# A change to a kernel

A Trainium2 kernel in raw Bass. Each change is traced through the code before it is run; then its result is given, and at the end why.

## The inputs

From the reference program:

~~~python
kernel_name = 'mk_xattn_ffn_d1_seqx_r8_f024b9'
~~~

The reference program's inputs, by name, type and shape:

~~~text
x: float32 [8, 256, 256]
ctx_512: float32 [8, 64, 64]
L0_xattn_Wq: float32 [256, 256]
L0_xattn_Wkv_expand: float32 [512, 64]
L0_xattn_Wout: float32 [256, 256]
L0_ffn_w1: float32 [1024, 256]
L0_ffn_g1: float32 [256]
L0_ffn_w2: float32 [1024, 256]
L0_ffn_g2: float32 [256]
L0_ffn_w3: float32 [256, 1024]
L0_ffn_g3: float32 [1024]
~~~

## The kernel

This version passes the check below. Parts that the changes do not touch are left out, as marked.

~~~python
import concourse.bass as bass
from concourse import mybir
from contextlib import ExitStack
fp32 = mybir.dt.float32
bf16 = mybir.dt.bfloat16
i16 = mybir.dt.int16
fp16 = mybir.dt.float16
ALU = mybir.AluOpType
ACT = mybir.ActivationFunctionType
AX = mybir.AxisListType
P = 128
ROUND = 1.5 * 2.0 ** 23
HALF_STEP = 2.0 ** -24
MASKED = -1.0e35
CLIP = 1e-4
def need(engine, semaphore, value):
    if value > 0:
        engine.wait_ge(semaphore, value)
def build_program(nc, x_d, xT_d, ctxT_d, wqT_d, wkvT_d, woutT_d, w1T_d, g1_d, w2T_d, g2_d, w3T_d, g3_d, out_d):
    B, S, D = x_d.shape
    L = ctxT_d.shape[0]
    SK = ctxT_d.shape[1] // (2 * B)
    H = w1T_d.shape[1]
    NH = 16
    HD = D // NH
    TB = S // P
    DC = D // P
    HC = H // P
    HPC = NH // DC
    PR = HPC // 2
    BD = TB * D
    NT = B * TB
    WN = H * D // P
    stack = ExitStack()
    with stack:
        def sb(name, shape, dt=fp32):
            return stack.enter_context(nc.sbuf_tensor(name, shape, dt))
        def bank(name, columns=512):
            return stack.enter_context(nc.psum_tensor(name, [P, columns], fp32))
        def sem(name):
            return stack.enter_context(nc.semaphore(name))
        x_sb = sb("x_sb", [P, NT * D])
        xT = sb("xT", [P, DC, NT * P])
        wq_in = sb("wq_in", [P, DC, D])
        wqT = sb("wqT", [P, DC, D])
        woutT = sb("woutT", [P, DC, D])
        wkvT = sb("wkvT", [L, 2 * D])
        ctxT = sb("ctxT", [L, B, 2, SK])
        w_in = sb("w_in", [P, 3 * WN])
        g12 = sb("g12", [P, 2, D])
        g3b = sb("g3b", [P, H])
        ident = sb("ident", [P, P])
        ident_h = sb("ident_h", [P, P], bf16)
        ident_s = sb("ident_s", [P, P], bf16)
        ones = sb("ones", [P, P])
        mean_w = sb("mean_w", [P, P])
        mask_h = sb("mask_h", [P, HPC, SK], bf16)
        mask_s = sb("mask_s", [P, HPC, SK], bf16)
        head_of = sb("head_of", [P, HPC])
        head_in = sb("head_in", [P, PR])
        row_sel = sb("row_sel", [P, HPC])
        neg_sel = sb("neg_sel", [P, HPC, SK], bf16)
        key_half = sb("key_half", [P, 2])
        kT = sb("kT", [P, DC, B * SK])
        v_all = sb("v_all", [P, B, D])
        k_diag = sb("k_diag", [P, 2, DC, PR, SK])
        v_pair = sb("v_pair", [P, 2, 2 * PR, 2, HD])
        neg_half = sb("neg_half", [P, TB])
        ln_bn = sb("ln_bn", [P, B, TB, 6])
        ln_mv = sb("ln_mv", [P, B, TB, 2])
        ln_ve = sb("ln_ve", [P, B, TB])
        ln_rstd = sb("ln_rstd", [P, B, TB])
        qT = sb("qT", [P, DC, S])
        max_part = sb("max_part", [P, 2 * TB, 4, HPC])
        maxT = sb("maxT", [P, P], bf16)
        probs = sb("probs", [P, TB, NH * SK])
        half_sum = sb("half_sum", [P, TB, NH, SK // 2])
        row_sum = sb("row_sum", [P, TB, NH])
        recip = sb("recip", [P, TB, NH])
        recip_w = sb("recip_w", [P, TB, D])
        probsT = sb("probsT", [P, 2 * PR, S])
        recipT = sb("recipT", [P, DC, S])
        attnT = sb("attnT", [P, DC, S])
        abs_sum = sb("abs_sum", [P, 3])
        w_s = sb("w_s", [P, 3])
# ... lines 86 to 106 left out
        q_x = sb("q_x", [P, TB, 2, D], fp16)
        xqT = sb("xqT", [P, NT, 2 * DC, P], fp16)
        gate = w_in[:, 0:2 * H].rearrange("p (t h) -> p t h", t=2)
        c_h = w_in[:, 2 * H:4 * H].rearrange("p (t h) -> p t h", t=2)
# ... lines 111 to 125 left out
        wide = bank("wide", 2048)
# ... lines 127 to 130 left out
        GROUPS = ((0, 1), (1, 2), (2, 4), (4, 8))
        x_in = [sem(f"x_in{i}") for i in range(len(GROUPS))]
        xT_in = [sem(f"xT_in{i}") for i in range(len(GROUPS))]
        def group(b):
            return next(i for i, (first, end) in enumerate(GROUPS) if first <= b < end)
# ... lines 136 to 138 left out
        ones_set, warm_set, mean_set, ident_set, mask_set, sel_in_set, small_set, const_set = map(sem, (
            "ones_set", "warm_set", "mean_set", "ident_set", "mask_set", "sel_in_set", "small_set", "const_set"))
# ... lines 141 to 144 left out
        q_done, qT_ready, kp_ready, kp0_ready, vp_ready = map(sem, (
            "q_done", "qT_ready", "kp_ready", "kp0_ready", "vp_ready"))
        scores_done, max_ready, shifted, probs_ready, half_ready, sums_ready, recip_ready, recip_wide = map(sem, (
            "scores_done", "max_ready", "shifted", "probs_ready", "half_ready", "sums_ready", "recip_ready",
            "recip_wide"))
# ... lines 150 to 169 left out
        stored = (sem("stored_even"), sem("stored_odd"))
        def top_half(ap):
            return ap.bitcast(bf16).rearrange("p (n two) -> p n two", two=2)[:, :, 1]
        def live(b):
            return 0 <= b < B
        def live_tile(T):
            return 0 <= T < NT
        def last_tile(T):
            return T == NT - 1
        def x_tile(b, t):
            return x_sb[:, b * BD + t * D:b * BD + (t + 1) * D]
        with nc.Block() as block:
            @block.sync
            def _(sp):
                def load_x(i):
                    first, end = GROUPS[i]
                    sp.dma_start(x_sb[:, first * BD:end * BD].rearrange("p (n d) -> p n d", d=D),
                                 x_d[first:end].rearrange("b (t p) d -> p (b t) d", p=P)).then_inc(x_in[i], 16)
                def load_xT(i):
                    first, end = GROUPS[i]
                    sp.dma_start(xT[:, :, first * S:end * S],
                                 xT_d[:, first * S:end * S].rearrange("(c p) n -> p c n", p=P)).then_inc(xT_in[i], 16)
                def load_w(i, w):
                    sp.dma_start(w_in[:, i * WN:(i + 1) * WN].rearrange("p (c h) -> p c h", h=w.shape[1]),
                                 w.rearrange("(c p) h -> p c h", p=P)).then_inc(w_ld[i], 16)
# ... lines 195 to 213 left out
                def tokens_T(b):
                    need(sp, qx_ready, 2 * b + 2)
                    sp.dma_start_transpose(xqT[:, b * TB:(b + 1) * TB, :, :].rearrange("p t n k -> p (t n) k"),
                                           q_x[:].rearrange("p t w d -> p (t w d)")).then_inc(xqT_landed[b % 2], 16)
                def hidden_T(T, t):
                    sp.wait_ge(qh_ready, T + 1)
                    need(sp, down_done, T - 1)
                    sp.dma_start_transpose(hT[:, t, :, :], q_h[:, t, :]).then_inc(hT_landed[t], 16)
                def store(T, t):
                    sp.wait_ge(y_ready, T + 1)
                    sp.dma_start(out_d.rearrange("b s d -> (b s) d")[T * P:(T + 1) * P, :],
                                 y[:, t, :]).then_inc(stored[t], 16)
# ... lines 226 to 239 left out
            def _(pool):
                g = nc.gpsimd
                g.memset(ones[:], 1.0).then_inc(warm_set, 1)
                g.memset(mean_w[:], float(HD) ** -0.5 / D).then_inc(mean_set, 1)
                g.memset(ident[:], 1.0).then_inc(ones_set, 1)
                g.memset(ident_h[:], 1.0).then_inc(ones_set, 1)
                g.memset(ident_s[:], 1.0).then_inc(ones_set, 1)
                g.memset(mask_h[:], 0.0).then_inc(ones_set, 1)
                g.memset(mask_s[:], 0.0).then_inc(ones_set, 1)
                g.memset(head_of[:], 1.0).then_inc(ones_set, 1)
                g.memset(key_half[:], 1.0).then_inc(ones_set, 1)
                g.memset(neg_half[:], -0.5)
                g.memset(max_part[:], 0.0).then_inc(small_set, 1)
                pool.wait_ge(ones_set, 7)
                g.affine_select(out=head_of[:], in_=head_of[:], compare_op=ALU.is_ge, fill=0.0, base=0,
                                pattern=[[-HD, HPC]], channel_multiplier=1).then_inc(ones_set, 1)
                pool.wait_ge(ones_set, 8)
                g.affine_select(out=head_of[:], in_=head_of[:], compare_op=ALU.is_ge, fill=0.0, base=HD - 1,
                                pattern=[[HD, HPC]], channel_multiplier=-1).then_inc(ones_set, 1)
                g.affine_select(out=ident[:], in_=ident[:], compare_op=ALU.is_equal, fill=0.0, base=0,
                                pattern=[[-1, P]], channel_multiplier=1).then_inc(ident_set, 1)
                pool.wait_ge(ones_set, 9)
                g.tensor_tensor(out=head_in[:], in0=head_of[:, 0:PR], in1=head_of[:, PR:HPC],
                                op=ALU.add).then_inc(sel_in_set, 1)
                g.affine_select(out=ident_h[:], in_=ident_h[:], compare_op=ALU.is_equal, fill=0.0, base=0,
                                pattern=[[-1, P]], channel_multiplier=1).then_inc(mask_set, 1)
                g.affine_select(out=ident_s[:], in_=ident_s[:], compare_op=ALU.is_equal, fill=0.0, base=-SK,
                                pattern=[[-1, P]], channel_multiplier=1).then_inc(mask_set, 1)
                g.affine_select(out=mask_h[:], in_=mask_h[:], compare_op=ALU.is_ge, fill=MASKED, base=0,
                                pattern=[[0, HPC], [-1, SK]], channel_multiplier=1).then_inc(mask_set, 1)
                g.affine_select(out=mask_s[:], in_=mask_s[:], compare_op=ALU.is_ge, fill=MASKED, base=-SK,
                                pattern=[[0, HPC], [-1, SK]], channel_multiplier=1).then_inc(mask_set, 1)
                g.affine_select(out=key_half[:, 0:1], in_=key_half[:, 0:1], compare_op=ALU.is_ge, fill=0.0,
                                base=SK - 1, pattern=[[0, 1]], channel_multiplier=-1)
                g.affine_select(out=key_half[:, 1:2], in_=key_half[:, 1:2], compare_op=ALU.is_ge, fill=0.0,
                                base=-SK, pattern=[[0, 1]], channel_multiplier=1).then_inc(small_set, 1)
                def keys(b):
                    need(pool, scores_done, 2 * (b - 1))
                    n = 1 if b == 0 else DC
                    g.tensor_tensor(
                        out=k_diag[:, b % 2, 0:n, :, :],
                        in0=kT[:, 0:n, b * SK:(b + 1) * SK].unsqueeze(2).to_broadcast([P, n, PR, SK]),
                        in1=head_in[:].unsqueeze(1).unsqueeze(3).to_broadcast([P, n, PR, SK]),
                        op=ALU.mult).then_inc(kp_ready, 1)
                def values(b):
                    if b < 4:
                        need(pool, v_ready, b // 2 + 1)
                    else:
                        need(pool, v_rest, b // 2 - 1)
                    need(pool, pv_done, b - 1)
                    g.tensor_tensor(
                        out=v_pair[:, b % 2, :, :, :], in0=v_all[:, b, :].rearrange("p (n h d) -> p n h d", h=2, d=HD),
                        in1=key_half[:].unsqueeze(1).unsqueeze(3).to_broadcast([P, 2 * PR, 2, HD]),
                        op=ALU.mult).then_inc(vp_ready, 1)
                def norm(b, n):
                    need(pool, stats_done, b + n)
                    g.tensor_scalar(ln_ve[:, b:b + n, :], ln_mv[:, b:b + n, :, 1], 1e-5, None, ALU.add).then_inc(ve_done, n)
                    need(pool, ve_done, b + n)
                    g.tensor_tensor(out=ln_rstd[:, b:b + n, :], in0=ln_ve[:, b:b + n, :],
                                    in1=neg_half[:].unsqueeze(1).to_broadcast([P, n, TB]),
                                    op=ALU.pow).then_inc(rstd_done, n)
                def half_sums(b):
                    need(pool, sums_ready, b)
                    for t in range(TB):
                        need(pool, probs_ready, 2 * b + t + 1)
                        e = probs[:, t, :].rearrange("p (n h k) -> p n h k", h=2, k=SK // 2)
                        last = g.tensor_tensor(out=half_sum[:, t, :, :], in0=e[:, :, 0, :], in1=e[:, :, 1, :],
                                               op=ALU.add)
                    last.then_inc(half_ready, 1)
                def factor(b):
                    need(pool, b_stats, b + 1)
                    g.tensor_scalar(fb_ve[:, b, :], fb_mv[:, b, :, 1], 1.0 + 1e-8, 1e-13, ALU.mult,
                                    ALU.add).then_inc(b_ve, 1)
                    need(pool, b_ve, b + 1)
                    g.tensor_tensor(out=fb_a[:, b, :], in0=fb_ve[:, b, :], in1=neg_half[:], op=ALU.pow).then_inc(b_a, 1)
                    need(pool, b_a, b + 1)
                    g.tensor_scalar(fb_127a[:, b, :], fb_a[:, b, :], 127 * HALF_STEP, None, ALU.mult).then_inc(b_127a, 1)
                def token_scales(b):
                    need(pool, u_max_ready, b + 1)
                    g.tensor_tensor(out=um_x[:, b, :, :], in0=u_max[:, b, :, :],
                                    in1=fb_a[:, b, :].unsqueeze(2).to_broadcast([P, TB, 2]),
                                    op=ALU.mult).then_inc(um_scaled, 1)
                    need(pool, um_scaled, b + 1)
                    g.tensor_scalar(m_x[:, b, :, :], um_x[:, b, :, :], CLIP, None, ALU.max).then_inc(mx_ready, 1)
                def token_quant_scales(b):
                    need(pool, b_127a, b + 1)
                    need(pool, rmx_ready, b + 1)
                    g.tensor_tensor(out=qs_x[:, b, :, :], in0=rm_x[:, b, :, :],
                                    in1=fb_127a[:, b, :].unsqueeze(2).to_broadcast([P, TB, 2]),
                                    op=ALU.mult).then_inc(qsx_ready, 1)
                def product_scales(b, n):
                    need(pool, mx_ready, b + n)
                    some = slice(b, b + n)
                    g.tensor_tensor(out=dq_x[:, some, :, :].rearrange("p b t w -> p (b t) w"),
                                    in0=m_x[:, some, :, :].rearrange("p b t w -> p (b t) w"),
                                    in1=w_ath[:, 0:2].unsqueeze(1).to_broadcast([P, n * TB, 2]),
                                    op=ALU.mult).then_inc(dqx_ready, n)
                    need(pool, dqx_ready, b + n)
# ... lines 338 to 346 left out
                def step(instruction):
                    steps[0] += 1
                    instruction.then_inc(ws_step, 1)
                    pool.wait_ge(ws_step, steps[0])
                sq, poly, log, diff, small = (w_tmp[:, n, :] for n in range(5))
                def series():
                    pool.wait_ge(ws_ready, 1)
                    step(g.tensor_tensor(out=sq, in0=w_s[:], in1=w_s[:], op=ALU.mult))
                    step(g.tensor_scalar(poly, sq, 1.0 / 13, 1.0 / 11, ALU.mult, ALU.add))
                    for n in (9, 7, 5, 3, 1):
                        step(g.tensor_tensor(out=poly, in0=poly, in1=sq, op=ALU.mult))
                        step(g.tensor_scalar(poly, poly, 1.0 / n, None, ALU.add))
                    step(g.tensor_tensor(out=poly, in0=poly, in1=w_s[:], op=ALU.mult))
# ... lines 360 to 372 left out
                def ternary(i):
                    need(pool, tanh_ready, i + 1)
                    pool.dma_start(wT[:, i * WN:(i + 1) * WN], w_int[:, i % 2, :]).then_inc(tern_ld[i], 16)
# ... lines 376 to 414 left out
                def gained(T, t):
                    need(pool, hh_ready, T + 1)
                    need(pool, qh_ready, T - 1)
                    g.tensor_tensor(out=c_h[:, t, :], in0=hh[:, t, :], in1=g3b[:], op=ALU.mult).then_inc(c_ready, 1)
                def scales(T, t, b):
                    now = slice(t, t + 1)
                    need(pool, sq_ready, T + 1)
                    g.tensor_scalar(ms_h[:, now], sum_sq[:, now], 1e-8, None, ALU.add).then_inc(ms_ready, 1)
                    need(pool, ms_ready, T + 1)
                    g.tensor_tensor(out=r_h[:, now], in0=ms_h[:, now], in1=neg_half[:, 0:1],
                                    op=ALU.pow).then_inc(r_ready, 1)
                    need(pool, r_ready, T + 1)
                    need(pool, boundx_ready, b + 1)
                    need(pool, dqh_ready, T - 1)
                    g.tensor_tensor(out=bound_h[:, t, :], in0=r_h[:, now].to_broadcast([P, 2]), in1=bound_x[:, b, t, :],
                                    op=ALU.mult).then_inc(bound_ready, 1)
                pool.wait_ge(g3_ld, 16)
                token_quant_scales(5)
                factor(6)
                for T in range(NT):
# ... lines 435 to 448 left out
                    scales(T, t, b)
            @block.tensor
            def _(pe):
                def transpose(out, in_, n=P):
                    return nc.tensor.matmul(out, in_, ident[0:n, 0:n], is_transpose=True, start=True, stop=True)
                def keep_warm(n):
                    for _ in range(n):
                        nc.tensor.matmul(wide[:, 512:512 + P], ones[:], ones[:], start=True, stop=True)
                def value_of(b):
                    nc.tensor.matmul(value_banks[b // 2][:, b % 2 * D:(b % 2 + 1) * D], ctxT[:, b, :, :],
                                     wkvT[:, D:2 * D], start=True, stop=True).then_inc(v_done, 1)
                def keys_rest(c, bank_):
                    nc.tensor.matmul(bank_[:, 0:(B - 2) * SK], wkvT[:, c * P:(c + 1) * P],
                                     ctxT[:, 2:B, 0, :], start=True, stop=True).then_inc(kT_done, 1)
                def query(b, oc):
                    if oc == 0:
                        pe.wait_ge(xT_in[group(b)], 16)
                        need(pe, qT_ready, b)
                    for kc in range(DC):
                        last = nc.tensor.matmul(bank5[:, oc * S:(oc + 1) * S], wqT[:, kc, oc * P:(oc + 1) * P],
                                                xT[:, kc, b * S:(b + 1) * S], start=(kc == 0), stop=(kc == DC - 1))
                    last.then_inc(q_done, 1)
                def scores(b):
                    need(pe, probs_ready, 2 * b)
                    for h, (to_token, mask) in enumerate(((ident_h, mask_h), (ident_s, mask_s))):
                        rows = slice(h * SK, (h + 1) * SK)
                        nc.tensor.matmul(wide[:, h * 512:(h + 1) * 512], to_token[rows, :], mask[rows, :, :],
                                         start=True, stop=True)
                    need(pe, qT_ready, b + 1)
                    need(pe, kp_ready, b + 1)
                    if b == 0:
                        pe.wait_ge(kp0_ready, 1)
                    for t in range(TB):
                        for c in range(DC):
                            for h in range(2):
                                rows = slice(h * SK, (h + 1) * SK)
                                n = (t * 2 + h) * 512 + c * PR * SK
                                last = nc.tensor.matmul(wide[:, n:n + PR * SK], qT[rows, c, t * P:(t + 1) * P],
                                                        k_diag[rows, b % 2, c, :, :], start=(t == 1 and c == 0),
                                                        stop=True, skip_group_check=True)
                        last.then_inc(scores_done, 1)
                def maxima_T(b):
                    need(pe, parts_ready, b + 1)
                    need(pe, qT_ready, b + 1)
                    parts = max_part[:].rearrange("p i q n -> p (i q n)")
                    nc.tensor.matmul((bank5 if b else bank6)[:].bitcast(bf16)[:, 0:P], top_half(parts), ident_h[:],
                                     is_transpose=True, start=True, stop=True).then_inc(maxT_done, 1)
                def subtract_maxima(b):
                    need(pe, maxT_ready, b + 1)
                    for i in range(4):
                        rows = slice(32 * i, 32 * i + 32)
                        last = nc.tensor.matmul(wide[:, i * 512:(i + 1) * 512], maxT[rows, :], neg_sel[rows, :, :],
                                                start=False, stop=True, skip_group_check=True)
                    last.then_inc(shifted, 1)
                def recip_T(b):
                    need(pe, recip_wide, b + 1)
                    need(pe, pT_ready, 4 * b + 3)
                    for c in range(DC):
                        for t in range(TB):
                            last = transpose(bank4[:, c * S + t * P:c * S + (t + 1) * P], recip_w[:, t, c * P:(c + 1) * P])
                    last.then_inc(rT_done, 1)
                def probs_T(b, t):
                    need(pe, probs_ready, 2 * b + t + 1)
                    for c in range(2):
                        if (t, c) == (1, 0):
                            need(pe, res_done, b)
                        if (t, c) == (1, 1):
                            need(pe, pT_ready, 4 * b + 1)
                        for i in range(PR):
                            n = c * PR + i
                            last = transpose(probs_banks[2 * t + c][:, i * P:(i + 1) * P],
                                             probs[:, t, n * P:(n + 1) * P])
                        last.then_inc(pT_done, 1)
                def weigh(b):
                    need(pe, pT_ready, 4 * b + 4)
                    need(pe, vp_ready, b + 1)
                    need(pe, rT_ready, b + 1)
                    for c in range(DC):
                        for r in range(PR):
                            last = nc.tensor.matmul(bank4[32 * r:32 * r + 32, c * S:(c + 1) * S],
                                                    v_pair[:, b % 2, c * PR + r, :, :], probsT[:, c * PR + r, :],
                                                    start=True, stop=True)
                    last.then_inc(pv_done, 1)
                def project(b):
                    need(pe, attnT_ready, b + 1)
                    for t in range(TB):
                        for c in range(DC):
                            last = nc.tensor.matmul(bank4[:, t * D:(t + 1) * D], attnT[:, c, t * P:(t + 1) * P],
                                                    woutT[:, c, :], start=(c == 0), stop=(c == DC - 1))
                    last.then_inc(wo_done, 1)
                pe.wait_ge(warm_set, 1)
                keep_warm(8)
                pe.wait_ge(mean_set, 1)
                pe.wait_ge(wq_ld, 16)
                for kc in range(DC):
                    last = nc.tensor.matmul(wide[:, 0:D], mean_w[:], wq_in[:, kc, :], start=(kc == 0),
                                            stop=(kc == DC - 1))
                last.then_inc(mean_done, 1)
                keep_warm(4)
                pe.wait_ge(wkv_ld, 16)
# ... lines 549 to 579 left out
                def iteration(j):
# ... lines 581 to 600 left out
                    if j == 2:
                        pe.wait_ge(abs_done, 3)
                        nc.tensor.matmul(bank6[:, 0:3], ones[:], abs_sum[:], start=True, stop=True).then_inc(wsum_done, 1)
                    project(j)
                for j in range(B - 1):
                    iteration(j)
                def up(T, w):
# ... lines 608 to 612 left out
                    for n in range(H // 512):
                        for c in range(DC):
                            cols = w * WN + c * H + n * 512
                            last = nc.tensor.matmul(wide[:, (w * 2 + n) * 512:(w * 2 + n + 1) * 512],
                                                    xqT[:, T, w * DC + c, :], wT[:, cols:cols + 512],
                                                    start=(c == 0), stop=(c == DC - 1))
                    last.then_inc((up1_done, up2_done)[w], 1)
                def down(T, t):
                    need(pe, hT_landed[t], 16 * (T // TB + 1))
                    if T == 0:
                        need(pe, res_done, B)
                    need(pe, y_ready, T - 1)
                    w_cols = wT[:, 2 * WN:3 * WN].rearrange("p (n o) -> p n o", o=D)
                    for n in range(HC):
                        last = nc.tensor.matmul(down_banks[t][:, 0:D], hT[:, t, n, :], w_cols[:, n, :],
                                                start=(n == 0), stop=(n == HC - 1))
                    last.then_inc(down_done, 1)
                for i in range(3):
                    pe.wait_ge(tern_ld[i], 16)
# ... lines 632 to 650 left out
            def _(act):
                a = nc.scalar
                def query_copy(b):
                    need(act, q_done, DC * (b + 1))
                    need(act, scores_done, 2 * b)
                    a.copy(qT[:].rearrange("p c s -> p (c s)"), bank5[:]).then_inc(qT_ready, 1)
                def probs_T_copy(b, t):
                    for c in range(2):
                        need(act, pT_done, 4 * b + 2 * t + c + 1)
                        a.copy(probsT[:, c * PR:(c + 1) * PR, t * P:(t + 1) * P],
                               probs_banks[2 * t + c][:].rearrange("p (n s) -> p n s", s=P)).then_inc(pT_ready, 1)
                def recip_widen(b):
                    need(act, recip_ready, b + 1)
                    need(act, rT_done, b)
                    a.copy(recip_w[:].rearrange("p t (n d) -> p (t n) d", d=HD),
                           recip[:].rearrange("p t n -> p (t n)").unsqueeze(2).to_broadcast(
                               [P, TB * NH, HD])).then_inc(recip_wide, 1)
                def recip_T_copy(b):
                    need(act, rT_done, b + 1)
                    a.copy(recipT[:].rearrange("p c s -> p (c s)"), bank4[:]).then_inc(rT_ready, 1)
                def exponentials(b):
                    need(act, shifted, b + 1)
                    need(act, rstd_done, b + 1)
                    need(act, half_ready, b)
                    for t in range(TB):
                        need(act, pT_done, 4 * b - 2 + 2 * t)
                        a.activation(probs[:, t, :], wide[:, t * 1024:(t + 1) * 1024], ACT.Exp,
                                     scale=ln_rstd[:, b, t:t + 1]).then_inc(probs_ready, 1)
                def abs_sums(i):
                    act.wait_ge(w_ld[i], 16)
                    a.activation(wT[:, i * WN:(i + 1) * WN], w_in[:, i * WN:(i + 1) * WN], ACT.Abs,
                                 accum_out=abs_sum[:, i:i + 1]).then_inc(abs_done, 1)
                def weight_tanh(i):
                    act.wait_ge(inv_ready, 1)
                    if i == 2:
                        act.wait_ge(tern_ld[0], 16)
                    a.activation(w_int[:, i % 2, :], w_in[:, i * WN:(i + 1) * WN], ACT.Tanh,
                                 scale=w_inv[:, i:i + 1]).then_inc(tanh_ready, 1)
                def quantise(b):
                    need(act, qsx_ready, b + 1)
                    if b:
                        act.wait_ge(xqT_landed[(b - 1) % 2], 16 * ((b - 1) // 2 + 1))
                    for t in range(TB):
                        for w in range(2):
                            last = a.activation(q_x[:, t, w, :], u[:, b % 2, t, w, :], ACT.Identity,
                                                scale=qs_x[:, b, t, w:w + 1])
                        last.then_inc(qx_ready, 1)
                act.dma_start(wq_in[:], wqT_d.rearrange("(c p) o -> p c o", p=P)).then_inc(wq_ld, 16)
                act.dma_start(xT[:, :, 0:S], xT_d[:, 0:S].rearrange("(c p) n -> p c n", p=P)).then_inc(xT_in[0], 16)
                act.wait_ge(kT_done, 2)
                a.copy(kT[:, 1, 0:2 * SK], wide[:, 1536:1536 + 2 * SK]).then_inc(kT1_set, 1)
                query_copy(0)
                act.wait_ge(sel_sum, 1)
                a.activation(neg_sel[:], row_sel[:].unsqueeze(2).to_broadcast([P, HPC, SK]), ACT.Copy,
                             scale=-1.0).then_inc(sel_ready, 1)
                query_copy(1)
                exponentials(0)
                act.wait_ge(kT_done, 4)
                a.copy(kT[:, 1, 2 * SK:B * SK], bank7[:, 0:(B - 2) * SK]).then_inc(kT3_set, 1)
                for b in (4, 6):
                    act.wait_ge(v_done, b + 2)
# ... lines 712 to 714 left out
                def iteration(j):
# ... lines 716 to 730 left out
                    if j == 5:
                        act.wait_ge(ws_ready, 1)
                        a.activation(w_ln[:, 0, :], w_s[:], ACT.Ln, bias=1.0, scale=1.0).then_inc(ln_out, 1)
                        a.activation(w_ln[:, 1, :], w_s[:], ACT.Ln, bias=1.0, scale=-1.0).then_inc(ln_out, 1)
                        a.activation(warm_exp[:], ln_rstd[:, 0, 0:1], ACT.Exp)
                for j in range(B - 1):
                    iteration(j)
                def silu(T, t, b):
                    need(act, up1_done, T + 1)
                    need(act, dqx_ready, b + 1)
                    if T == 0:
                        act.wait_ge(tanh_ready, 3)
                    need(act, hh_ready, T - 1)
                    a.activation(gate[:, t, :], wide[:, 0:H], ACT.Silu,
                                 scale=dq_x[:, b, t, 0:1]).then_inc(gate_ready, 1)
                def square(T, t, b):
                    need(act, hh_ready, T + 1)
                    need(act, rootx_ready, b + 1)
                    a.activation(sq_junk[:, t, :], hh[:, t, :], ACT.Square, scale=root_x[:, b, t, 1:2],
                                 accum_out=sum_sq[:, t:t + 1]).then_inc(sq_ready, 1)
                def quantise_hidden(T, t):
                    need(act, qsh_ready, T + 1)
                    need(act, hT_landed[t], 16 * (T // TB))
                    a.activation(q_h[:, t, :], c_h[:, t, :], ACT.Identity,
                                 scale=qs_h[:, t:t + 1]).then_inc(qh_ready, 1)
# ... lines 756 to 763 left out
                for T in range(NT + 1):
                    t = T % TB
                    if T > 0 and live_tile(T + 1):
                        silu(T + 1, 1 - t, (T + 1) // TB)
                    if T > 0 and live_tile(T):
                        square(T, t, T // TB)
                    if T == 3:
                        quantise(6)
                    if T == 5:
                        quantise(7)
                    if live_tile(T - 1):
                        quantise_hidden(T - 1, 1 - t)
            @block.vector
            def _(dve):
                v = nc.vector
                def measure(b):
                    dve.wait_ge(x_in[group(b)], 16)
                    for t in range(TB):
                        v.bn_stats(ln_bn[:, b, t, :], x_tile(b, t)).then_inc(bn_done, 1)
                def aggregate(b):
                    need(dve, bn_done, 2 * b + 2)
                    for t in range(TB):
                        last = v.bn_aggr(ln_mv[:, b, t, :], ln_bn[:, b, t, :])
                    last.then_inc(stats_done, 1)
                def by_head(ap, t):
                    return ap[:].rearrange("p (t n k) -> p t n k", t=TB, k=SK)[:, t, :, :]
                def top_halves(q):
                    return top_half(max_part[:].rearrange("p i q n -> p (i q n)")).rearrange(
                        "p (i q n) -> p i q n", i=2 * TB, q=4)[:, :, q, :]
                def maximum(b, t):
                    need(dve, scores_done, 2 * b + t + 1)
                    need(dve, maxT_done, b)
                    v.tensor_reduce(out=max_part[:, 2 * t:2 * t + 2, 0, :],
                                    in_=by_head(wide, t).rearrange("p (g n) k -> p g n k", g=2), op=ALU.max,
                                    axis=AX.X).then_inc(max_ready, 1)
                def split_maxima(b):
                    need(dve, max_ready, 2 * b + 2)
                    v.tensor_tensor(max_part[:, :, 1, :], max_part[:, :, 0, :], top_halves(0),
                                    ALU.subtract).then_inc(rest_ready, 1)
                    need(dve, rest_ready, b + 1)
                    v.tensor_tensor(max_part[:, :, 2, :], max_part[:, :, 1, :], top_halves(1),
                                    ALU.subtract).then_inc(parts_ready, 1)
                def maxima_T_copy(b):
                    need(dve, maxT_done, b + 1)
                    need(dve, shifted, b)
                    v.tensor_copy(maxT[:].bitcast(fp32), (bank5 if b else bank6)[:, 0:P // 2]).then_inc(maxT_ready, 1)
                def sums(b):
                    need(dve, half_ready, b + 1)
                    v.tensor_reduce(out=row_sum[:], in_=half_sum[:], op=ALU.add, axis=AX.X).then_inc(sums_ready, 1)
                    need(dve, sums_ready, b + 1)
                    need(dve, recip_wide, b)
                    v.reciprocal(recip[:], row_sum[:]).then_inc(recip_ready, 1)
                def divide(b):
                    need(dve, pv_done, b + 1)
                    need(dve, rT_ready, b + 1)
                    v.tensor_tensor(attnT[:].rearrange("p c s -> p (c s)"), bank4[:],
                                    recipT[:].rearrange("p c s -> p (c s)"), ALU.mult).then_inc(attnT_ready, 1)
                def residual(b):
                    need(dve, wo_done, b + 1)
                    cols = slice(b * BD, (b + 1) * BD)
                    v.tensor_tensor(x_sb[:, cols], bank4[:], x_sb[:, cols], ALU.add).then_inc(res_done, 1)
                def measure_sum(b):
                    need(dve, res_done, b + 1)
                    for t in range(TB):
                        v.bn_stats(fb_bn[:, b, t, :], x_tile(b, t)).then_inc(b_bn, 1)
                def aggregate_sum(b):
                    need(dve, b_bn, 2 * b + 2)
                    for t in range(TB):
                        last = v.bn_aggr(fb_mv[:, b, t, :], fb_bn[:, b, t, :])
                    last.then_inc(b_stats, 1)
                def centre_gain(b):
                    need(dve, b_stats, b + 1)
                    need(dve, qx_ready, 2 * (b - 1))
                    for t in range(TB):
                        last = v.scalar_tensor_tensor(
                            out=u[:, b % 2, t, :, :], in0=x_tile(b, t).unsqueeze(1).to_broadcast([P, 2, D]),
                            scalar=fb_mv[:, b, t, 0:1], in1=g12[:], op0=ALU.subtract, op1=ALU.mult)
                    last.then_inc(u_ready, 1)
                def token_max(b):
                    need(dve, u_ready, b + 1)
                    v.tensor_reduce(out=u_max[:, b, :, :], in_=u[:, b % 2, :, :, :], op=ALU.max, axis=AX.X,
                                    apply_absolute_value=True).then_inc(u_max_ready, 1)
                def token_recip(b):
                    need(dve, mx_ready, b + 1)
                    v.reciprocal(rm_x[:, b, :, :], m_x[:, b, :, :]).then_inc(rmx_ready, 1)
                def weight_means():
                    dve.wait_ge(wsum_done, 1)
                    v.tensor_scalar(w_inv[:], bank6[:, 0:3], 1.0 / (H * D), 1e-8, ALU.mult, ALU.add).then_inc(winv_sum, 1)
                    v.tensor_scalar(w_s[:], bank6[:, 0:3], 1.0 / (H * D), None, ALU.mult).then_inc(ws_ready, 1)
                    dve.wait_ge(winv_sum, 1)
                    v.reciprocal(w_inv[:], w_inv[:]).then_inc(inv_ready, 1)
                def weight_branch():
                    dve.wait_ge(ws_ready, 1)
                    v.tensor_scalar(w_tmp[:, 4, :], w_s[:], 0.25, None, ALU.is_lt).then_inc(small_ready, 1)
                dve.wait_ge(ident_set, 1)
                v.tensor_reduce(
                    out=row_sel[:], in_=ident[:].rearrange("p (i q n) -> p n i q", i=4, q=4)[:, :, :, 0:3],
                    op=ALU.add, axis=AX.XY).then_inc(sel_sum, 1)
                dve.wait_ge(mean_done, 1)
                v.scalar_tensor_tensor(
                    out=wqT[:], in0=wq_in[:], scalar=float(HD) ** -0.5,
                    in1=wide[:, 0:D].unsqueeze(1).to_broadcast([P, DC, D]), op0=ALU.mult,
                    op1=ALU.subtract).then_inc(wqT_set, 1)
                dve.wait_ge(kT_done, 1)
                v.tensor_copy(kT[:, 0, 0:2 * SK], wide[:, 1024:1024 + 2 * SK]).then_inc(kT0_set, 1)
                dve.wait_ge(sel_in_set, 1)
                dve.wait_ge(kT1_set, 1)
                v.tensor_tensor(k_diag[:, 0, 1, :, :], kT[:, 1, 0:SK].unsqueeze(1).to_broadcast([P, PR, SK]),
                                head_in[:].unsqueeze(2).to_broadcast([P, PR, SK]), ALU.mult).then_inc(kp0_ready, 1)
                measure(0)
                aggregate(0)
                dve.wait_ge(kT_done, 3)
                v.tensor_copy(kT[:, 0, 2 * SK:B * SK], bank6[:, 0:(B - 2) * SK]).then_inc(kT2_set, 1)
                def values_copy(b):
                    dve.wait_ge(v_done, b + 2)
                    v.tensor_copy(v_all[:, b:b + 2, :].rearrange("p b d -> p (b d)"),
                                  value_banks[b // 2][:]).then_inc(v_ready, 1)
                dve.wait_ge(small_set, 1)
                maximum(0, 0)
                maximum(0, 1)
                split_maxima(0)
                maxima_T_copy(0)
                values_copy(0)
                values_copy(2)
                measure(1)
                aggregate(1)
                def iteration(j):
# ... lines 891 to 933 left out
                def gated(T, t):
                    need(dve, gate_ready, T + 1)
                    need(dve, up2_done, T + 1)
                    v.tensor_tensor(hh[:, t, :], gate[:, t, :], wide[:, H:2 * H], ALU.mult).then_inc(hh_ready, 1)
                def gained(T, t):
                    need(dve, hh_ready, T + 1)
                    need(dve, qh_ready, T - 1)
                    v.tensor_tensor(c_h[:, t, :], hh[:, t, :], g3b[:], ALU.mult).then_inc(last_c_ready, 1)
                def hidden_max(T, t):
                    if last_tile(T):
                        dve.wait_ge(last_c_ready, 1)
                    else:
                        need(dve, c_ready, T + 1)
                    v.tensor_reduce(out=c_max[:, t:t + 1], in_=c_h[:, t, :], op=ALU.max, axis=AX.X,
                                    apply_absolute_value=True).then_inc(cm_ready, 1)
                def hidden_scale(T, t):
                    one = slice(t, t + 1)
                    need(dve, cm_ready, T + 1)
                    v.reciprocal(rm_h[:, one], c_max[:, one]).then_inc(rmh_ready, 1)
                    need(dve, rmh_ready, T + 1)
                    need(dve, bound_ready, T + 1)
                    v.tensor_scalar(qs_h[:, one], rm_h[:, one], 127 * HALF_STEP, bound_h[:, t, 0:1], ALU.mult,
                                    ALU.min).then_inc(qsh_ready, 1)
                    v.tensor_scalar(dq_h[:, T % 4:T % 4 + 1], c_max[:, one], bound_h[:, t, 1:2], w_down[:, 2:3],
                                    ALU.mult, ALU.max).then_inc(dqh_ready, 1)
                def finish(T, t, b):
                    need(dve, down_done, T + 1)
                    need(dve, dqh_ready, T + 1)
                    need(dve, stored[t], 16 * b)
                    v.scalar_tensor_tensor(out=y[:, t, :], in0=down_banks[t][:, 0:D], scalar=dq_h[:, T % 4:T % 4 + 1],
                                           in1=x_sb[:, T * D:(T + 1) * D], op0=ALU.mult,
                                           op1=ALU.add).then_inc(y_ready, 1)
                token_recip(5)
                residual(6)
# ... lines 968 to 973 left out
                for T in range(NT + 3):
                    t = T % TB
                    if T > 0 and live_tile(T):
                        gated(T, t)
                    if T == 1:
# ... lines 979 to 987 left out
                        token_recip(6)
                    if live_tile(T - 1):
                        hidden_scale(T - 1, 1 - t)
                    if T == 2:
                        centre_gain(7)
                    if T == 3:
                        token_max(7)
                    if live_tile(T - 3):
                        finish(T - 3, 1 - t, (T - 3) // TB)
                    if T == 4:
                        token_recip(7)
_INS = ["x", "ctx_512", "L0_xattn_Wq", "L0_xattn_Wkv_expand", "L0_xattn_Wout", "L0_ffn_w1", "L0_ffn_g1",
        "L0_ffn_w2", "L0_ffn_g2", "L0_ffn_w3", "L0_ffn_g3"]
def laid_out(inputs):
    import numpy as np
    arrays = {name: np.asarray(inputs[name]) for name in _INS}
    D = arrays["x"].shape[-1]
    hd = D // 16
    rows = np.arange(D).reshape(2, 2, 4, hd).transpose(1, 0, 2, 3).reshape(D)
    wkv, ctx = arrays["L0_xattn_Wkv_expand"], arrays["ctx_512"]
    return {
        "x": arrays["x"],
        "xT": arrays["x"].reshape(-1, D).T,
        "ctxT": np.repeat(ctx[:, None], 2, axis=1).reshape(-1, ctx.shape[-1]).T,
        "wqT": arrays["L0_xattn_Wq"][rows].T,
        "wkvT": np.concatenate([wkv[:D][rows], wkv[D:]]).T,
        "woutT": arrays["L0_xattn_Wout"].T,
        "w1T": arrays["L0_ffn_w1"].T, "g1": arrays["L0_ffn_g1"],
        "w2T": arrays["L0_ffn_w2"].T, "g2": arrays["L0_ffn_g2"],
        "w3T": arrays["L0_ffn_w3"].T, "g3": arrays["L0_ffn_g3"],
    }
def kernel(**inputs):
    import numpy as np
    import concourse.bacc as bacc
    from concourse.bass_utils import run_bass_kernel_spmd
    nc = bacc.Bacc("TRN2", target_bir_lowering=False, num_devices=1)
    arrays, args = {}, []
    for name, value in laid_out(inputs).items():
        a = np.ascontiguousarray(value)
        arrays[f"in_{name}"] = a
        args.append(nc.dram_tensor(f"in_{name}", a.shape, mybir.dt.from_np(a.dtype), kind="ExternalInput").ap())
    out = nc.dram_tensor("out", inputs["x"].shape, fp32, kind="ExternalOutput").ap()
    build_program(nc, *args, out)
    r = run_bass_kernel_spmd(nc, [arrays], core_ids=[0])
    return r.results[0]["out"]
~~~

## The check

Each version is built for the chip and then run in the instruction-level simulator with its race detector on. The run must end, and the outputs must be finite and agree with the reference within bounds. A version can fail by a data race, a semaphore race, a deadlock, NaN or inf, wrong values, a read of memory that it has not written, or a refusal by the build. The simulator fills memory that was never written with NaN and refuses most reads of bytes that still belong to an earlier tile. The race detector takes semaphore waits and drains, with what follows from them, as order. Queue order serves between TensorE's matmuls and transposes, except in the row-tile case below; on another engine it does not order a compute instruction's write after an earlier compute instruction's read, whatever the distance. It also counts as data races, when nothing orders them, two engines on one PSUM bank and 32-partition quadrant, reads included; two matmuls from different row tiles of one tiling mode into one bank and quadrant; and two Pool instructions in which different Q7 cores both read or both write the same 16 partitions, the cores being counted from each operand's start partition. A wait on an engine's compute instruction covers its earlier compute instructions. Most reads of SBUF or PSUM bytes last written under another tensor's name are refused, padding included.

## Change 1, to the kernel above

~~~diff
--- before.py
+++ after.py
@@ -57,13 +57,14 @@
         mask_h = sb("mask_h", [P, HPC, SK], bf16)
         mask_s = sb("mask_s", [P, HPC, SK], bf16)
         head_of = sb("head_of", [P, HPC])
-        head_in = sb("head_in", [P, PR])
+        head_four = sb("head_four", [P, PR])
+        head_in = sb("head_in", [P, 2])
         row_sel = sb("row_sel", [P, HPC])
         neg_sel = sb("neg_sel", [P, HPC, SK], bf16)
         key_half = sb("key_half", [P, 2])
         kT = sb("kT", [P, DC, B * SK])
         v_all = sb("v_all", [P, B, D])
-        k_diag = sb("k_diag", [P, 2, DC, PR, SK])
+        k_diag = sb("k_diag", [P, 2, DC, 2, SK])
         v_pair = sb("v_pair", [P, 2, 2 * PR, 2, HD])
         neg_half = sb("neg_half", [P, TB])
         ln_bn = sb("ln_bn", [P, B, TB, 6])
@@ -259,7 +260,10 @@
                 g.affine_select(out=ident[:], in_=ident[:], compare_op=ALU.is_equal, fill=0.0, base=0,
                                 pattern=[[-1, P]], channel_multiplier=1).then_inc(ident_set, 1)
                 pool.wait_ge(ones_set, 9)
-                g.tensor_tensor(out=head_in[:], in0=head_of[:, 0:PR], in1=head_of[:, PR:HPC],
+                g.tensor_tensor(out=head_four[:], in0=head_of[:, 0:PR], in1=head_of[:, PR:HPC],
+                                op=ALU.add).then_inc(ones_set, 1)
+                pool.wait_ge(ones_set, 10)
+                g.tensor_tensor(out=head_in[:], in0=head_four[:, 0:2], in1=head_four[:, 2:4],
                                 op=ALU.add).then_inc(sel_in_set, 1)
                 g.affine_select(out=ident_h[:], in_=ident_h[:], compare_op=ALU.is_equal, fill=0.0, base=0,
                                 pattern=[[-1, P]], channel_multiplier=1).then_inc(mask_set, 1)
@@ -278,8 +282,8 @@
                     n = 1 if b == 0 else DC
                     g.tensor_tensor(
                         out=k_diag[:, b % 2, 0:n, :, :],
-                        in0=kT[:, 0:n, b * SK:(b + 1) * SK].unsqueeze(2).to_broadcast([P, n, PR, SK]),
-                        in1=head_in[:].unsqueeze(1).unsqueeze(3).to_broadcast([P, n, PR, SK]),
+                        in0=kT[:, 0:n, b * SK:(b + 1) * SK].unsqueeze(2).to_broadcast([P, n, 2, SK]),
+                        in1=head_in[:].unsqueeze(1).unsqueeze(3).to_broadcast([P, n, 2, SK]),
                         op=ALU.mult).then_inc(kp_ready, 1)
                 def values(b):
                     if b < 4:
@@ -478,15 +482,17 @@
                     need(pe, kp_ready, b + 1)
                     if b == 0:
                         pe.wait_ge(kp0_ready, 1)
-                    for t in range(TB):
-                        for c in range(DC):
-                            for h in range(2):
-                                rows = slice(h * SK, (h + 1) * SK)
-                                n = (t * 2 + h) * 512 + c * PR * SK
-                                last = nc.tensor.matmul(wide[:, n:n + PR * SK], qT[rows, c, t * P:(t + 1) * P],
-                                                        k_diag[rows, b % 2, c, :, :], start=(t == 1 and c == 0),
+                    for c in range(DC):
+                        for turn in range(2):
+                            for i in range(4):
+                                t = (i + turn) % 2
+                                rows = slice(32 * i, 32 * i + 32)
+                                n = (t * 2 + i // 2) * 512 + c * 256 + i % 2 * 128
+                                last = nc.tensor.matmul(wide[:, n:n + 128], qT[rows, c, t * P:(t + 1) * P],
+                                                        k_diag[rows, b % 2, c, :, :],
+                                                        start=(t == 1 and c == 0 and turn == 0),
                                                         stop=True, skip_group_check=True)
-                        last.then_inc(scores_done, 1)
+                    last.then_inc(scores_done, TB)
                 def maxima_T(b):
                     need(pe, parts_ready, b + 1)
                     need(pe, qT_ready, b + 1)
@@ -868,8 +874,8 @@
                 v.tensor_copy(kT[:, 0, 0:2 * SK], wide[:, 1024:1024 + 2 * SK]).then_inc(kT0_set, 1)
                 dve.wait_ge(sel_in_set, 1)
                 dve.wait_ge(kT1_set, 1)
-                v.tensor_tensor(k_diag[:, 0, 1, :, :], kT[:, 1, 0:SK].unsqueeze(1).to_broadcast([P, PR, SK]),
-                                head_in[:].unsqueeze(2).to_broadcast([P, PR, SK]), ALU.mult).then_inc(kp0_ready, 1)
+                v.tensor_tensor(k_diag[:, 0, 1, :, :], kT[:, 1, 0:SK].unsqueeze(1).to_broadcast([P, 2, SK]),
+                                head_in[:].unsqueeze(2).to_broadcast([P, 2, SK]), ALU.mult).then_inc(kp0_ready, 1)
                 measure(0)
                 aggregate(0)
                 dve.wait_ge(kT_done, 3)
~~~

### Trace

1. Hunks in order.
 - Allocation: `head_four` [P, 4] is new, `head_in` shrinks to [P, 2], and `k_diag` shrinks to [P, 2, DC, 2, SK].
 - Pool setup: `head_four` gets the old sum and increments `ones_set`. A wait for 10 follows, then the sum of its halves goes to `head_in` with `sel_in_set`.
 - `keys`: broadcast shapes go from PR to 2.
 - `scores`: the loop becomes c, turn, i with 32-row slices and 128-column outputs in `wide`; `scores_done` gets one increment of TB at the end.
 - Vector: the first product for c = 1 takes the new shapes.

2. Sizes. `key_half`, `mask_h[rows]` and the 512-column banks fit D = 256, HD = 16, DC = 2, HPC = 8, PR = 4, SK = 64, TB = 2. SBUF use falls: `k_diag` halves from 4096 to 2048 bytes per partition, and `head_four` adds only 16 bytes. Space is no concern.

3. Pool setup. `ones_set` stands at 7 after the memsets, 8 after the first `affine_select` on `head_of`, and 9 after the second. The `pool.wait_ge(ones_set, 9)` orders the read of `head_of` by the `head_four` sum. That sum makes 10, and `pool.wait_ge(ones_set, 10)` precedes the read of `head_four`. Nothing else printed increments `ones_set`, and 10 is reachable only through this sum. All operands start at partition 0, so each Q7 core stays on its own partitions. `head_four` is fully written before its first read.

4. Contents of `head_in`. `head_of[p, n]` is 1 where p // 16 = n. `head_four[p, r]` is 1 where (p // 16) mod 4 = r. Adding columns 0:2 and 2:4 gives 1 where (p // 16) mod 2 = r. In a 32-row slice i, the first 16 rows select r = 0 and the next 16 r = 1. These are heads 2i and 2i + 1 of chunk c.

5. `keys` and the vector product. For b = 0, n = 1, so Pool writes `k_diag[:, 0, 0:1]` as [P, 1, 2, 64], and both inputs broadcast to that shape. The vector engine writes `k_diag[:, 0, 1, :, :]`, [P, 2, 64], after `sel_in_set` and `kT1_set`. PE waits for `kp_ready` 1 and `kp0_ready` 1, so both halves are there. For b = 1, slot 1, n = 2. For b = 7, `need(pool, scores_done, 12)` means `scores` 0 to 5 are done, the last reader of slot 1 being b = 5. Both operands are in SBUF. This closes.

6. Output columns. Old: head r of half h and chunk c sat at (t*2+h)*512 + c*256 + r*64. New: i gives bank t*2 + i // 2 and offset c*256 + (i % 2)*128 + r'*64, so r = (i % 2)*2 + r'. For i = 3, t = 1, c = 1 the start is 1536 + 256 + 128 = 1920 and the end 2048. The layout is unchanged, and the 32-row contraction drops only rows that were multiplied by zero. The operand starts 0, 32, 64 and 96 are legal row-tile positions, and both operands share them.

7. Bits. Banks 0 and 1 (t = 0) receive the mask matmul with `start=True`, so the scores add. In banks 2 and 3, start is true for t = 1, c = 0, turn = 0: that is i = 1 (bank 2) and i = 3 (bank 3). Turn 1 brings i = 0 to bank 2 and i = 2 to bank 3 with start false onto other columns, whose bits are clear, so they overwrite. In issue order the values are right. Does anything enforce that order between i = 1 and i = 0?

8. Issue list for c = 0:
 - turn 0: i=0 bank 0; i=1 bank 2; i=2 bank 1; i=3 bank 3.
 - turn 1: i=0 bank 2; i=1 bank 0; i=2 bank 3; i=3 bank 1.
 The list repeats for c = 1 with the columns moved by 256. Bank 0 is therefore written by row tile 0 (rows 0-31) and by row tile 1 (rows 32-63), in the same 32-row tiling mode, with all 128 output partitions and so all four quadrants. Bank 2 has the same pair; banks 1 and 3 have tiles 2 and 3.

9. Is there an ordering line between those matmuls? The loop body holds only `nc.tensor.matmul(...)`. There is no wait inside, and the only increment is `last.then_inc(scores_done, TB)` after the loop. The rotation by `turn` puts four instructions between the two writers of a bank. Issue 1 to issue 5 is the same row tile, which queue order serves. Issue 5 (tile 0) to issue 6 (tile 1) crosses row tiles, so tile 1's write to bank 0 is not ordered after tile 0's. The Trainium skill's PSUM page says that two TensorE writes from different row tiles of one tiling mode in one bank and quadrant collide, that disjoint columns do not help, and that software must synchronise them. The check counts exactly this as a data race. Distance may make an overlap unlikely in time, but it is not a wait.

10. Did the earlier version meet the same pair? Its rows h*64 wrote only banks t*2 + h: tile 0 in banks 0 and 2, tile 1 in banks 1 and 3. `subtract_maxima` puts row slice i in bank i alone. So each bank had one row tile per phase, and the new loop ends that in `scores`.

11. From c = 0 to c = 1: bank 0 is written last by tile 1 at issue 6, then by tile 0 at issue 9. That is another unordered pair, in every batch.

12. `scores_done`. It now moves 0, 2, 4 and so on. `maximum(0, 0)` waits for 1 and `maximum(0, 1)` for 2; both are met by the final matmul, whose completion covers the earlier ones. `query_copy(b)` waits for 2b, which is met. No wait becomes unreachable, so no deadlock arises. The left-out `iteration` bodies may hold further calls, but not lines inside this loop.

13. `subtract_maxima(b)` in the same 32-row mode follows `maxT_ready`, which hangs on the maxima and hence on `scores_done`. That pair is ordered by semaphores.

14. Weighing. Values, shapes, setup and semaphore counts hold. What remains is two row tiles writing each of the four `wide` banks with no wait between them, starting with the first `scores(0)` on every schedule. The forecast is a data race on a PSUM bank, met first at bank 0 or bank 2. The remaining doubt is whether the detector takes the chain through the same-tile matmul as enough.

Verdict before the run: it fails with a data race (chance of passing: 13 in 100).

### Result

The version failed with a data race.

~~~text
PsumBankConflict: PSUM bank conflict (core 0): PE WRITE(wide) and the earlier PE WRITE(wide) both use PSUM bank 2, partitions 0-31, and nothing orders them: the earlier instruction is PE instruction #25 and engine PE is only synchronized with PE instructions through #20. PSUM collision: two Tensor Engine matmuls from different row tiles (stationary operands at SBUF partitions 32 and 0, tiling mode 32x128) write the same PSUM bank quadrant (partitions 0-127 and 0-127) without ordering. The PE array runs different row tiles of one tiling mode concurrently; on trn2 this is NRT error 1004 (PSUM_COLLISION) at 4 or more fp32 columns per matmul and silently wrong sums at 1-2 columns.
Prior Instruction I-680 :  PE Matmult out=[dt.float32@wide_set+1152:[[2048, 128], [1, 128]]] in=[dt.float32@k_diag_set+16384:[[512, 32], [1, 128]], dt.float32@qT_set+16512:[[512, 32], [1, 128]]] start_tensor_calc=True stop_tensor_calc=True tile_size=(32, 128) tile_position=(32, 0) 
Current Instruction I-683 :  PE Matmult out=[dt.float32@wide_set+1024:[[2048, 128], [1, 128]]] in=[dt.float32@k_diag_set:[[512, 32], [1, 128]], dt.float32@qT_set+128:[[512, 32], [1, 128]]] start_tensor_calc=False stop_tensor_calc=True tile_size=(32, 128) tile_position=(0, 0) 
~~~

## Trying a fix

Step 9 names the fault. The message's pair is issue 2 (I-680, tile row 32, i = 1) and issue 5 (I-683, tile row 0, i = 0), both in bank 2 for c = 0. A completion wait must separate turns; with turn outermost, one wait also covers step 11.

~~~diff
--- before.py
+++ after.py
@@ -170,4 +170,5 @@
         hT_landed = (sem("hT_landed_even"), sem("hT_landed_odd"))
         stored = (sem("stored_even"), sem("stored_odd"))
+        turn_done = sem("turn_done")
         def top_half(ap):
             return ap.bitcast(bf16).rearrange("p (n two) -> p n two", two=2)[:, :, 1]
@@ -483,6 +484,6 @@
                     if b == 0:
                         pe.wait_ge(kp0_ready, 1)
-                    for c in range(DC):
-                        for turn in range(2):
+                    for turn in range(2):
+                        for c in range(DC):
                             for i in range(4):
                                 t = (i + turn) % 2
@@ -493,4 +494,7 @@
                                                         start=(t == 1 and c == 0 and turn == 0),
                                                         stop=True, skip_group_check=True)
+                        if turn == 0:
+                            last.then_inc(turn_done, 1)
+                            pe.wait_ge(turn_done, b + 1)
                     last.then_inc(scores_done, TB)
                 def maxima_T(b):
~~~

Within a turn each bank now has one row tile for both c, and the wait covers all eight matmuls of turn 0 before tiles swap banks. The start flags still fall on the first scores in banks 2 and 3, so turn 1 overwrites clear columns. The count reaches b + 1 from an increment already issued, so no deadlock. One more semaphore is used. A second fault in left-out lines is the main risk, and it looks small. Chance of passing: 89 in 100.

The patched version passed the check.

The pass confirms that one wait on `turn_done` in each call, with `turn` outermost, is enough order for the check; the patched version was not run on a chip. This cures the fault. It gives up the overlap between the two turns and keeps the four row tiles side by side within each. In the cause, "must separate turns" is too strong: a bank for each row slice would also serve in `scores`, but the mask writes, the start flags and the readers of `wide` would have to follow.

## Why change 1 failed

The Trainium skill's PSUM page gives the rule: software has to order two row tiles of one tiling mode in one bank and quadrant. Before the change, `n = (t * 2 + h) * 512 + c * PR * SK` kept each 64-row tile in its own banks. A chip could be harmed too (not run): that page measured error 1004 at 4 or more fp32 columns per matmul, and these write 128.

The trace in hindsight. The cause was right. Steps 8 and 9 decided it: the issue list and the absence of any wait in the loop.

Step 9 is false in "puts four instructions between the two writers of a bank". That holds for banks 0 and 1 (issues 1 and 6, 3 and 8). Banks 2 and 3 have only two between them (issues 2 and 5, 4 and 7).

Step 14 left open bank 0 or bank 2, and the run reported bank 2. Its doubt about a chain through a same-tile matmul does not touch the reported pair, since tile 1 issues nothing between issues 2 and 5. Step 12 holds for the patched version too: `scores_done` still rises by TB, after the last matmul of turn 1.

To carry over. When a matmul's contraction is cut into smaller row slices, list row tile against PSUM bank for each instruction in issue order. Two row tiles of one mode in one bank and quadrant need a wait or an explicit drain between them, or separate banks, whatever their columns or distance.
